# A change to a kernel

A Trainium2 kernel in raw Bass. Each change is traced through the code before it is run; then its result is given, and at the end why.

## The inputs

From the reference program:

~~~python
kernel_name = 'mk_gnn_resnorm_d1_gnn_r8_c74cbb'
_drawn_inputs = setup_inputs
def setup_inputs(seed: int=0):
    np.random.seed(seed)
    _w = jnp.asarray
    def _rec_inputs():
        import jax
        import jax.numpy as jnp
        _gk = jax.random.key(seed)
        x = -0.0003713 + 1 * jax.random.normal(jax.random.fold_in(_gk, 1), (6250, 256), jnp.float32)
        src = jax.random.randint(jax.random.fold_in(_gk, 2), (100000,), 0, 6250, jnp.int32)
        dst = jnp.minimum((6250 * jax.random.uniform(jax.random.fold_in(_gk, 3), (100000,)) ** 2.0).astype(jnp.int32), 49999)
        _o = jnp.argsort(dst, stable=True)
        src = src[_o]
        dst = dst[_o]
        edge_attr_64 = 0.000189758 + 1.00013 * jax.random.normal(jax.random.fold_in(_gk, 12), (100000, 64), jnp.float32)
        return (x, src, dst, edge_attr_64)
    x, src, dst, edge_attr_64 = _rec_inputs()
    def _L0_gnn_setup():
        import jax, jax.numpy as jnp
        import numpy as np
        N_NODES = 6250
        N_EDGES = 100000
        NODE_IN = 256
        EDGE_OUT = 64
        GLOBAL_IN = 128
        NODE_OUT = 256
        HIDDEN = 512
        N_GRAPHS = 64
        key = jax.random.key(seed)
        ks = jax.random.split(key, 8)
        x = jax.random.normal(ks[0], (N_NODES, NODE_IN), dtype=jnp.float32)
        edge_index = jax.random.randint(ks[1], (2, N_EDGES), 0, N_NODES, dtype=jnp.int64)
        edge_attr = jax.random.normal(ks[2], (N_EDGES, EDGE_OUT), dtype=jnp.float32)
        u = jax.random.normal(ks[3], (N_GRAPHS, GLOBAL_IN), dtype=jnp.float32)
        batch = jnp.sort(jax.random.randint(ks[4], (N_NODES,), 0, N_GRAPHS, dtype=jnp.int64))
        in_dim = NODE_IN + EDGE_OUT + GLOBAL_IN
        b1s = 1.0 / np.sqrt(in_dim)
        b2s = 1.0 / np.sqrt(HIDDEN)
        W1 = jax.random.uniform(ks[5], (in_dim, HIDDEN), dtype=jnp.float32, minval=-b1s, maxval=b1s)
        b1 = jnp.zeros((HIDDEN,), dtype=jnp.float32)
        W2 = jax.random.uniform(ks[6], (HIDDEN, NODE_OUT), dtype=jnp.float32, minval=-b2s, maxval=b2s)
        b2 = jnp.zeros((NODE_OUT,), dtype=jnp.float32)
        return {'x': x, 'edge_index': edge_index, 'edge_attr': edge_attr, 'u': u, 'batch': batch, 'W1': W1, 'b1': b1, 'W2': W2, 'b2': b2}
    _L0_gnn_all = _L0_gnn_setup()
    _L0_gnn_in = {k: v for k, v in _L0_gnn_all.items() if k in ('u', 'W1', 'b1', 'W2', 'b2')}
    del _L0_gnn_all
    return {'x': x, 'src': src, 'dst': dst, 'edge_attr_64': edge_attr_64, 'L0_gnn_u': _L0_gnn_in['u'], 'L0_gnn_W1': _L0_gnn_in['W1'], 'L0_gnn_b1': _L0_gnn_in['b1'], 'L0_gnn_W2': _L0_gnn_in['W2'], 'L0_gnn_b2': _L0_gnn_in['b2']}
def setup_inputs(seed=0):
    import zlib
    import numpy as np
    out = dict(_drawn_inputs(seed))
    spreads = {'L0_gnn_b1': (0.0, 0.1), 'L0_gnn_b2': (0.0, 0.1)}
    factors = {}
    for name, (base, spread) in spreads.items():
        noise = np.random.default_rng([zlib.crc32(name.encode()), seed]).standard_normal(out[name].shape)
        drawn = base * np.exp(spread * noise) if base else spread * noise
        out[name] = jnp.asarray(drawn.astype(out[name].dtype))
    for name, factor in factors.items():
        out[name] = (out[name] * factor).astype(out[name].dtype)
    return out
~~~

## The kernel

This version passes the check below. Parts that the changes do not touch are left out, as marked.

~~~python
from contextlib import ExitStack
import concourse.bass as bass
from concourse import mybir
F32 = mybir.dt.float32
BF16 = mybir.dt.bfloat16
I16 = mybir.dt.int16
I32 = mybir.dt.int32
U32 = mybir.dt.uint32
ALU = mybir.AluOpType
ACT = mybir.ActivationFunctionType
AX = mybir.AxisListType
P = 128
NODES, DIM = 6250, 256
EDGES, FEAT = 100000, 64
HID = 512
EPS = 1e-5
ROW = FEAT + 1
TILES = 5
UNITS = 4
FULL_COLS = EDGES // P
PART_ROWS = EDGES - FULL_COLS * P
PASS_TURNS = 17
TURNS = 2 * PASS_TURNS
GROUPS = [(0, 3), (3, 2)]
DIRECT = sum(count for _, count in GROUPS)
DIRECT_AT = [(0,), (1, 2), (3,), (4,)]
DIRECT_COLS = PASS_TURNS * DIRECT
POOL_COLS = FULL_COLS - DIRECT_COLS
N_END = TURNS * UNITS
END_COLS = POOL_COLS - N_END * TILES
END_UNITS = [TILES, TILES, TILES, END_COLS + 1 - 3 * TILES]
assert 0 < END_UNITS[3] <= TILES and len(END_UNITS) == UNITS and PART_ROWS > 0
ALL_UNITS = N_END + len(END_UNITS)
END_TILES = sum(END_UNITS[2:])
SRC_COLS = FULL_COLS + 1
FINAL_ORDER = [*range(END_UNITS[3], TILES), *range(END_UNITS[3])]
SUM_TABLE = TILES - 1
HALVES = [(0, 13), (13, 12), (25, 13), (38, 12)]
OH_COLS = 13
BANK_COLS = 512 // ROW
DUP = 256.0
NP = 125
COLS = NODES // NP
TABLE_ROWS = P * COLS
XPART = 112
KX = DIM // P
KH = HID // P
PASS_COLS = COLS // 2
DENSE_TURNS = COLS // 2
PLAIN_TURNS = TURNS - DENSE_TURNS
X_PIECES = 8
X_PIECE = COLS * DIM // X_PIECES
assert X_PIECES <= PLAIN_TURNS
CHUNKS = 5
CC = COLS // CHUNKS
CHUNK_STEPS = CC // 2
STEPS = COLS // 2
PAIR = 2 * CHUNK_STEPS
PAIRS = STEPS // PAIR
CHUNK_ROW = CC * ROW
NW = 2 * NP
SAME_SLOTS = 2
SUM_SLOTS = 1
OUT_SLOTS = 4
def build(nc, x, src, attr, u, w1, b1, w2, b2, out):
    tables = [nc.dram_tensor(f"table{j}", [TABLE_ROWS, ROW], F32, kind="Internal").ap()
# ... lines 67 to 70 left out
    out_v = out.rearrange("(p c) d -> p (c d)", p=NP)
    table_v = [t.rearrange("(p c) r -> p (c r)", p=P) for t in tables]
    ctx = ExitStack()
    with ctx:
        def sb(name, shape, dt=F32):
            return ctx.enter_context(nc.sbuf_tensor(name, shape, dt))
        def pb(name, shape, dt=F32):
            return ctx.enter_context(nc.psum_tensor(name, shape, dt))
        def sem(name):
            return ctx.enter_context(nc.semaphore(name))
# ... lines 81 to 90 left out
        hid_bias = sb("hid_bias", [P, KH])
        xs = sb("xs", [P, COLS * DIM])
        pre = sb("pre", [P, COLS * HID // P * NP])
        x_stage = [sb(f"x_stage{q}", [P, DIM]) for q in range(2)]
        xt = sb("xt", [P, KX, NP])
        partial = sb("partial", [P, TILES * CHUNK_ROW])
        rcount = sb("rcount", [P, CC])
        stats = sb("stats", [P, 2, 2, 6])
# ... lines 99 to 104 left out
        src_parts = w2s[:, :, :].rearrange("p k n -> p (k n)")[:, 0:POOL_COLS + 1].bitcast(BF16).rearrange(
            "p (s c) -> p s c", s=2)
        parts_unit = [sb(f"parts_unit{s}", [P, 2, TILES], BF16) for s in range(UNITS)]
        src_unit = [sb(f"src_unit{s}", [P, TILES]) for s in range(UNITS)]
        t_dup = sb("t_dup", [P, TILES])
        idx = [sb(f"idx{s}", [P, TILES], U32) for s in range(UNITS)]
        HALF = 2 * TILES
        PART_LEN = 3 * FEAT + 2
        A_PARTS = HALF * FEAT
        A_SAME = A_PARTS + HALF * PART_LEN
        A_PAY = A_SAME + TILES * P
        A_ZERO = A_PAY + UNITS * TILES * ROW
        A_IDENT = A_ZERO + P // 2
        A_END = max(A_IDENT + P // 2, 2 * (KH * NW + 2 * DIM + NW) + CHUNK_ROW)
# ... lines 119 to 122 left out
        same = [area[:, A_SAME + b * TILES * P // 2:A_SAME + (b + 1) * TILES * P // 2].bitcast(BF16)
                .rearrange("p (t e) -> p t e", e=P) for b in range(2)]
        payload = [area[:, A_PAY + s * TILES * ROW:A_PAY + (s + 1) * TILES * ROW].rearrange("p (t r) -> p t r", r=ROW)
                   for s in range(UNITS)]
        zeros = area[:, A_ZERO:A_IDENT].bitcast(BF16)
        ident_b = area[:, A_IDENT:A_IDENT + P // 2].bitcast(BF16)
        at = 0
        node_area = []
        for length in (KH * NW, 2 * DIM, NW, CHUNK_ROW // 2):
            node_area.append([area[:, at + b * length:at + (b + 1) * length] for b in range(2)])
            at += 2 * length
        h_s, z, aggt, _ = node_area
        acc = [sb("acc0", [P, CHUNK_ROW])[:, :], area[:, at - CHUNK_ROW:at]]
        assert at <= A_END
        src_i = pre[:, 0:SRC_COLS].bitcast(I32)
        w1u = pre[:, 1024:1024 + HID]
        raw = [acc[0][:, q * FEAT:(q + count) * FEAT].rearrange("p (t f) -> p t f", f=FEAT) for q, count in GROUPS]
        parts = [sb(f"parts{g}", [P, count, PART_LEN], BF16) for g, (_, count) in enumerate(GROUPS)]
        node_of = sb("node_of", [P, OH_COLS * P], I16)
        src_direct = sb("src_direct", [P, len(HALVES), DIRECT_COLS])
        direct_sum = partial[:, 0:PASS_COLS * ROW]
        onehot = [partial[:, at:at + cols * P // 2].bitcast(BF16)
                  for at, cols in ((PASS_COLS * ROW, HALVES[0][1]),
                                   (PASS_COLS * ROW + HALVES[0][1] * P // 2, HALVES[1][1]))]
        assert PASS_COLS * (ROW + P // 2) <= TILES * CHUNK_ROW
        ps = pb("ps", [P, 8 * 512])
        rows_p = ps[:, 0:TILES * P]
        sums_p = ps[:, 2 * 512:2 * 512 + TILES * ROW]
        bias_p = ps[:, 3 * 512:3 * 512 + KH]
        xt_p = ps[:, 3 * 512:3 * 512 + KX * NP]
        pre_p = ps[:, 3 * 512:3 * 512 + KH * NP]
        direct_p = [ps[:, (4 + g) * 512:(4 + g) * 512 + min(BANK_COLS, PASS_COLS - g * BANK_COLS) * ROW]
                    for g in range(-(-PASS_COLS // BANK_COLS))]
        h_p = [ps[:, 2 * b * 512:(2 * b + 2) * 512] for b in range(2)]
        y_p = [ps[:, (4 + b) * 512:(5 + b) * 512] for b in range(2)]
        aggt_p = [ps[0:FEAT, (6 + b) * 512:(6 + b) * 512 + NW] for b in range(2)]
        s_fill = sem("s_fill")
        s_src = sem("s_src")
        s_srcf = sem("s_srcf")
        s_const = sem("s_const")
        s_zero = sem("s_zero")
        s_table = [sem(f"s_table{j}") for j in range(TILES)]
        s_attr = sem("s_attr")
        s_attr_hi = sem("s_attr_hi")
        s_attr_rest = sem("s_attr_rest")
        s_attr_mid = sem("s_attr_mid")
        s_attr_lo = sem("s_attr_lo")
        s_tail0 = sem("s_tail0")
        s_tail = sem("s_tail")
        s_raw = [sem(f"s_raw{g}") for g in range(2)]
        s_hi = sem("s_hi")
        s_rest = sem("s_rest")
        s_mid = sem("s_mid")
        s_lo = sem("s_lo")
        s_direct = sem("s_direct")
        s_onehot = sem("s_onehot")
        s_used = sem("s_used")
        s_pass = sem("s_pass")
        s_pass_out = sem("s_pass_out")
        s_w = sem("s_w")
        s_w2 = sem("s_w2")
        s_bias_p = sem("s_bias_p")
        s_bias = sem("s_bias")
        s_x = sem("s_x")
        s_staged = sem("s_staged")
        s_rows = sem("s_rows")
        s_same = sem("s_same")
        s_sums = sem("s_sums")
        s_dup = sem("s_dup")
        s_idx = sem("s_idx")
        s_pay = sem("s_pay")
        s_sent = sem("s_sent")
        s_xstage = sem("s_xstage")
        s_xb = sem("s_xb")
# ... lines 197 to 199 left out
        s_pre = sem("s_pre")
        s_own = sem("s_own")
        s_own_dve = sem("s_own_dve")
        s_own_pe = sem("s_own_pe")
# ... lines 204 to 220 left out
        s_shift = sem("s_shift")
        s_out = sem("s_out")
        s_store = sem("s_store")
        s_stored = sem("s_stored")
        block = ctx.enter_context(nc.Block())
        @block.sync
        def _(sp):
            sp.wait_ge(s_fill, 1)
            with nc.allow_non_contiguous_dma(reason="one edge per partition"):
                sp.dma_start(src_i[:, 0:POOL_COLS], src_main[:, 0:POOL_COLS]).then_inc(s_src, 16)
                sp.dma_start(src_i[:, POOL_COLS + 1:SRC_COLS], src_main[:, POOL_COLS:FULL_COLS]).then_inc(s_src, 16)
                sp.dma_start(src_i[0:PART_ROWS, POOL_COLS:POOL_COLS + 1],
                             src[FULL_COLS * P:EDGES].rearrange("(p o) -> p o", o=1)).then_inc(s_src, 16)
            def load_attr(k):
                sp.dma_start(attr_raw.rearrange("p t f -> p (t f)"),
                             attr_main[:, bass.ds(k * (HALF * FEAT), HALF * FEAT)]).then_inc(s_attr, 16)
            def load_raw(i, g, first):
                q, count = GROUPS[g]
                sp.wait_ge(s_lo, i * 2 + (g + 1))
                sp.dma_start(raw[g].rearrange("p t f -> p (t f)"),
                             attr_main[:, bass.ds(first * FEAT + (POOL_COLS + q) * FEAT, count * FEAT)]
                             ).then_inc(s_raw[g], 16)
            load_attr(0)
            load_raw(0, 0, 0)
            load_raw(0, 1, 0)
            sp.wait_ge(s_attr_lo, 1)
            load_attr(1)
            for j in range(TILES):
                sp.wait_ge(s_table[j], 16)
            sp.dma_start(w1x[:, :, :], w1[0:DIM, :].rearrange("(k p) n -> p k n", p=P)).then_inc(s_w, 16)
            sp.dma_start(w1u, w1[DIM + FEAT:DIM + FEAT + P, :]).then_inc(s_w, 16)
            with nc.allow_non_contiguous_dma(reason="a vector down the partitions"):
                sp.dma_start(u_col[:, :], u[0, :].rearrange("(p o) -> p o", o=1)).then_inc(s_w, 16)
                sp.dma_start(b1_col[:, :], b1.rearrange("(k p) -> p k", p=P)).then_inc(s_w, 16)
            sp.dma_start(b2_all[:, :], b2.partition_broadcast(P)).then_inc(s_w, 16)
            sp.dma_start(w1e[:, :], w1[DIM:DIM + FEAT, :]).then_inc(s_w2, 16)
            def turn(i, first):
                if first is not None:
                    load_raw(i + 1, 0, first)
                sp.wait_ge(s_attr_lo, i * 2 + 2)
                load_attr(i * 2 + 2)
                if first is not None:
                    load_raw(i + 1, 1, first)
                    sp.wait_ge(s_attr_lo, i * 2 + 3)
                    load_attr(i * 2 + 3)
            with sp.Fori(0, X_PIECES) as i:
                turn(i, i * DIRECT + DIRECT)
                for lo, hi in ((0, XPART), (XPART, NP)):
                    sp.dma_start(xs[lo:hi, bass.ds(i * X_PIECE, X_PIECE)],
                                 x_v[lo:hi, bass.ds(i * X_PIECE, X_PIECE)]).then_inc(s_x, 16)
            with sp.Fori(X_PIECES, PASS_TURNS - 1) as i:
                turn(i, i * DIRECT + DIRECT)
            with sp.Fori(PASS_TURNS - 1, TURNS - 1) as i:
                turn(i, i * DIRECT + DIRECT - DIRECT_COLS)
            turn(TURNS - 1, None)
            sp.wait_ge(s_tail0, 1)
            full = (END_TILES - 1) * FEAT
            at = (N_END + 2) * TILES * FEAT
            tail = attr_raw.rearrange("p t f -> p (t f)")
            sp.dma_start(tail[:, 0:full], attr_main[:, at:at + full]).then_inc(s_tail, 16)
            sp.dma_start(tail[0:PART_ROWS, full:full + FEAT], attr[FULL_COLS * P:EDGES, :]).then_inc(s_tail, 16)
            sp.wait_ge(s_staged, 2 * ALL_UNITS)
            sp.dma_start(w2s[:, :, :], w2.rearrange("(k p) n -> p k n", p=P)).then_inc(s_w2, 16)
            for j in FINAL_ORDER:
                uses = 1 + N_END + sum(j < tiles for tiles in END_UNITS) + (2 if j == SUM_TABLE else 0)
                sp.wait_ge(s_table[j], 16 * uses)
                sp.dma_start(partial[:, j * CHUNK_ROW:(j + 1) * CHUNK_ROW],
                             table_v[j][:, 0:CHUNK_ROW]).then_inc(s_part0[j], 16)
            def store_step(g, b):
                sp.wait_ge(s_out, g * 2 + 2)
                for lo, hi in ((0, XPART), (XPART, NP)):
                    sp.dma_start(out_v[lo:hi, bass.ds(g * (2 * DIM), 2 * DIM)],
                                 z[b][lo:hi, :]).then_inc(s_store, 16)
                sp.wait_ge(s_store, g * 32 + 32)
                sp.sem_inc(s_stored, 1)
            sp.sem_inc(s_stored, 2)
            with sp.Fori(0, PAIRS) as m:
                for s in range(PAIR):
                    store_step(m * PAIR + s, s % 2)
            for g in range(PAIRS * PAIR, STEPS):
                store_step(g, g % 2)
        @block.gpsimd
        def _(pool):
            nc.gpsimd.iota(src_i[:, POOL_COLS:POOL_COLS + 1], pattern=[[0, 1]], base=NODES,
                           channel_multiplier=1)
            nc.gpsimd.iota(spare_i[:, :], pattern=[[0, 1]], base=NODES, channel_multiplier=1).then_inc(s_fill, 1)
            pool.sem_inc(s_sent, OUT_SLOTS - 1)
            nc.gpsimd.iota(node_of[:, :].rearrange("p (c n) -> p c n", n=P), pattern=[[1, OH_COLS], [COLS, P]], base=0,
                           channel_multiplier=0).then_inc(s_const, 1)
            nc.gpsimd.memset(eps_col[:, :], EPS).then_inc(s_const, 1)
            nc.gpsimd.memset(ident[:, :], 0.0).then_inc(s_const, 1)
            nc.gpsimd.memset(same_weight[:, :], 1.0).then_inc(s_const, 1)
            pool.wait_ge(s_const, 4)
            nc.gpsimd.affine_select(out=ident[:, :], in_=ident[:, :], compare_op=ALU.not_equal, fill=1.0,
                                    base=0, pattern=[[-1, P]], channel_multiplier=1).then_inc(s_const, 1)
            nc.gpsimd.affine_select(out=same_weight[:, :], in_=same_weight[:, :], compare_op=ALU.is_ge, fill=DUP,
                                    base=0, pattern=[[-1, P]], channel_multiplier=1).then_inc(s_const, 1)
            pool.wait_ge(s_zero, 1)
            for j in range(TILES):
                pool.dma_start(table_v[j].rearrange("p (k w) -> p k w", k=CHUNKS),
                               partial[:, 0:CHUNK_ROW].unsqueeze(1).to_broadcast([P, CHUNKS, CHUNK_ROW])
                               ).then_inc(s_table[j], 16)
            def scatter_unit(n, s, passes, tiles=TILES):
                pool.wait_ge(s_idx, n + (1 + OUT_SLOTS))
                for j in range(tiles):
                    extra = passes if j == SUM_TABLE else 0
                    pool.wait_ge(s_table[j], n * 16 + 16 * (1 + extra))
                    pool.sem_inc(s_own, 1)
                    pool.indirect_dma_start(
                        out=tables[j], out_offset=bass.IndirectOffsetOnAxis(ap=idx[s][:, j:j + 1], axis=0),
                        in_=payload[s][:, j, :], in_offset=None, compute_op=ALU.add,
                        engine_sem=s_sent if j == tiles - 1 else None).then_inc(s_table[j], 16)
            def scatter_turns(first, end, passes):
                with pool.Fori(first, end) as i:
                    for s in range(UNITS):
                        scatter_unit(i * UNITS + s, s, passes)
            def add_pass(h, units):
                pool.wait_ge(s_pass_out, (h + 1) * len(direct_p))
                pool.wait_ge(s_table[SUM_TABLE], 16 * (1 + units + h))
                at = h * PASS_COLS * ROW
                pool.dma_start(table_v[SUM_TABLE][:, at:at + PASS_COLS * ROW], direct_sum,
                               accum_op=ALU.add).then_inc(s_table[SUM_TABLE], 16)
            scatter_turns(0, PASS_TURNS, 0)
            add_pass(0, PASS_TURNS * UNITS)
            scatter_turns(PASS_TURNS, 2 * PASS_TURNS, 1)
            add_pass(1, TURNS * UNITS)
            for s, tiles in enumerate(END_UNITS):
                scatter_unit(N_END + s, s, 2, tiles)
            def add_tables(k, b):
                pool.wait_ge(s_aggt_p, k * CHUNK_STEPS + CHUNK_STEPS)
                for j in range(1, TILES):
                    if j > 1:
                        pool.wait_ge(s_acc, (k - 1) * (TILES - 1) + (j - 1))
                    nc.gpsimd.tensor_tensor(acc[b], partial[:, 0:CHUNK_ROW] if j == 1 else acc[b],
                                            partial[:, j * CHUNK_ROW:(j + 1) * CHUNK_ROW],
                                            ALU.add).then_inc(s_acc, 1)
            def load_chunk(k):
                if k > 1:
                    pool.wait_ge(s_acc, (k - 1) * (TILES - 1))
                for j in range(TILES):
                    pool.dma_start(partial[:, j * CHUNK_ROW:(j + 1) * CHUNK_ROW],
                                   table_v[j][:, bass.ds(k * CHUNK_ROW, CHUNK_ROW)]).then_inc(s_part, 16)
            pool.wait_ge(s_acc0, TILES - 1)
            for k in range(1, CHUNKS):
                load_chunk(k)
                pool.wait_ge(s_part, k * (16 * TILES))
                add_tables(k, k % 2)
        @block.scalar
        def _(act):
            act.sem_inc(s_pay, SUM_SLOTS)
            act.sem_inc(s_xt, 1)
            act.wait_ge(s_srcf, 4)
            def stage(n, s, tiles=TILES):
                act.wait_ge(s_idx, n + 1)
                first = n * TILES
                nc.scalar.copy(src_unit[s][:, 0:tiles], srcf[:, bass.ds(first, tiles)]).then_inc(s_staged, 1)
                nc.scalar.copy(parts_unit[s][:, :, 0:tiles], src_parts[:, :, bass.ds(first, tiles)]).then_inc(s_staged, 1)
            def evacuate(n, s, tiles=TILES):
                act.wait_ge(s_sent, n + 1)
                act.wait_ge(s_sums, n + (1 + SAME_SLOTS))
                nc.scalar.copy(payload[s][:, 0:tiles, :], sums_p[:, 0:tiles * ROW].rearrange("p (t r) -> p t r", r=ROW)
                               ).then_inc(s_pay, 1)
            def stage_x(d, q):
                act.wait_ge(s_xb, d + 1)
                act.wait_ge(s_xt_p, d + 1)
                nc.scalar.copy(x_stage[q][0:NP, :], xs[0:NP, bass.ds(d * DIM, DIM)]).then_inc(s_xstage, 1)
            def save_xt(d):
                act.wait_ge(s_xt_p, d + 3)
                act.wait_ge(s_pre_p, d + 1)
                nc.scalar.copy(xt[:, :, :], xt_p.rearrange("p (k n) -> p k n", n=NP)).then_inc(s_xt, 1)
            def attr_high(k, a, tiles=HALF, first=False):
                if tiles == HALF:
                    act.wait_ge(s_attr, k * 16 + 16)
                else:
                    act.wait_ge(s_tail, 2 * 16)
                if not first:
                    act.wait_ge(s_sums, k * 2)
                nc.scalar.copy(attr_parts[a][:, 0:tiles, 0:FEAT], attr_raw[:, 0:tiles, :]).then_inc(s_attr_hi, 1)
            def attr_middle(k, a, tiles=HALF):
                act.wait_ge(s_attr_rest, k + 1)
                nc.scalar.copy(attr_parts[a][:, 0:tiles, FEAT + 2:2 * FEAT + 2],
                               attr_raw[:, 0:tiles, :]).then_inc(s_attr_mid, 1)
            def high_part(i, g, used):
                act.wait_ge(s_raw[g], i * 16 + 16)
                act.wait_ge(s_used, used)
                nc.scalar.copy(parts[g][:, :, 0:FEAT], raw[g]).then_inc(s_hi, 1)
            def middle_part(i, g):
                act.wait_ge(s_rest, i * 2 + (g + 1))
                nc.scalar.copy(parts[g][:, :, FEAT + 2:2 * FEAT + 2], raw[g]).then_inc(s_mid, 1)
            def turn(i, d, last=False):
                n = i * UNITS
                stage(n + 1, 1)
                if d is not None:
                    stage_x(d, 0)
                attr_high(i * 2 + 1, 1)
                evacuate(n, 0)
                if d is not None:
                    save_xt(d)
                attr_middle(i * 2 + 1, 1)
                stage(n + 2, 2)
                high_part(i, 1, i * (2 * DIRECT) + 2 * DIRECT)
                evacuate(n + 1, 1)
                middle_part(i, 1)
                stage(n + 3, 3)
                if d is not None:
                    stage_x(d + 1, 1)
                attr_high(i * 2 + 2, 0)
                evacuate(n + 2, 2)
                if d is not None:
                    save_xt(d + 1)
                attr_middle(i * 2 + 2, 0)
                stage(n + 4, 0)
                if not last:
                    high_part(i + 1, 0, i * (2 * DIRECT) + 2 * (DIRECT + GROUPS[0][1]))
                evacuate(n + 3, 3)
                if not last:
                    middle_part(i + 1, 0)
            def save_pass(h):
                act.wait_ge(s_pass, h + 1)
                if h == 1:
                    act.wait_ge(s_table[SUM_TABLE], 16 * (2 + PASS_TURNS * UNITS))
                at = 0
                for bank in direct_p:
                    n = bank.shape[1]
                    nc.scalar.copy(direct_sum[:, at:at + n], bank).then_inc(s_pass_out, 1)
                    at += n
            stage(0, 0)
            attr_high(0, 0, first=True)
            high_part(0, 0, 2 * DIRECT)
            attr_middle(0, 0)
            middle_part(0, 0)
            with act.Fori(0, PLAIN_TURNS) as i:
                turn(i, None)
            act.wait_ge(s_x, 2 * 16 * X_PIECES)
            with act.Fori(PLAIN_TURNS, PASS_TURNS) as i:
                turn(i, i * 2 - 2 * PLAIN_TURNS)
            save_pass(0)
            with act.Fori(PASS_TURNS, TURNS - 1) as i:
                turn(i, i * 2 - 2 * PLAIN_TURNS)
            turn(TURNS - 1, COLS - 2, last=True)
            save_pass(1)
            for s, tiles in enumerate(END_UNITS):
                if s + 1 < len(END_UNITS):
                    stage(N_END + s + 1, s + 1, END_UNITS[s + 1])
                if s == 0:
                    attr_high(2 * TURNS + 1, 1, END_TILES)
                    attr_middle(2 * TURNS + 1, 1, END_TILES)
                evacuate(N_END + s, s, tiles)
            act.sem_inc(s_aggt, 2)
            def save_aggt(g, b):
                act.wait_ge(s_aggt_p, g + (1 + PAIR))
                act.wait_ge(s_h_p, g + 1)
                nc.scalar.copy(aggt[b][0:FEAT, :], aggt_p[b]).then_inc(s_aggt, 1)
            def relu(g, b):
                act.wait_ge(s_hsum, g * 2 + (2 + 4))
                nc.scalar.activation(h_s[b], h_s[b], ACT.Relu).then_inc(s_h, 1)
            def normalize(g, b):
                act.wait_ge(s_mv, g * 2 + 2)
                nc.scalar.activation(std[0:NP, b, :], mv[0:NP, b, :, 1], ACT.Sqrt,
                                     bias=eps_col[0:NP, :]).then_inc(s_std, 1)
                act.wait_ge(s_shift, g + 1)
                for c in range(2):
                    nc.scalar.activation(z[b][0:NP, c * DIM:(c + 1) * DIM], z[b][0:NP, c * DIM:(c + 1) * DIM],
                                         ACT.Identity, scale=rstd[0:NP, b, c:c + 1],
                                         bias=shift[0:NP, b, c:c + 1]).then_inc(s_out, 1)
            def step(g, b, left=STEPS):
                if left > 2:
                    save_aggt(g + 2, b)
                if left > 1:
                    relu(g + 1, 1 - b)
                normalize(g, b)
            save_aggt(0, 0)
            save_aggt(1, 1)
            relu(0, 0)
            with act.Fori(0, PAIRS) as m:
                for s in range(PAIR):
                    step(m * PAIR + s, s % 2)
# ... lines 498 to 500 left out
        def _(pe):
# ... lines 502 to 507 left out
            def spread(n, s, tiles=TILES):
                pe.wait_ge(s_staged, n * 2 + 2)
                pe.wait_ge(s_same, n + SAME_SLOTS)
                for t in range(tiles):
                    for part in range(2):
                        last = nc.tensor.matmul(rows_p[:, t * P:(t + 1) * P],
                                                parts_unit[s][:, part, t:t + 1].to_broadcast([P, P]), ident_b,
                                                start=(part == 0), stop=(part == 1))
                last.then_inc(s_rows, 1)
            def add_up(n, s, half, tiles=TILES):
                pe.wait_ge(s_same, n + (1 + SAME_SLOTS))
                pe.wait_ge(s_pay, n + 1)
                if s % 2 == 0:
                    pe.wait_ge(s_attr_lo, half + 1)
                for t in range(tiles):
                    edges = same[s % 2][:, t, :]
                    row = attr_parts[s // 2][:, s % 2 * TILES + t, :]
                    nc.tensor.matmul(sums_p[:, t * ROW:(t + 1) * ROW], edges, row[:, 0:ROW], start=True, stop=False)
                    for low in range(2):
                        part_at = FEAT + 2 + low * FEAT
                        last = nc.tensor.matmul(sums_p[:, t * ROW:t * ROW + FEAT], edges,
                                                row[:, part_at:part_at + FEAT], start=False, stop=(low == 1))
                last.then_inc(s_sums, 1)
            def transpose_x(d, q):
                pe.wait_ge(s_xstage, d + 1)
                pe.wait_ge(s_pre, d + 1)
                for k in range(KX):
                    last = nc.tensor.transpose(xt_p[:, k * NP:(k + 1) * NP], x_stage[q][0:NP, k * P:(k + 1) * P],
                                               ident[0:NP, 0:NP])
                last.then_inc(s_xt_p, 1)
            def first_layer_x(d):
                pe.wait_ge(s_xt, d + 2)
                for k in range(KH):
                    for c in range(KX):
                        last = nc.tensor.matmul(pre_p[:, k * NP:(k + 1) * NP], w1x[:, c, k * P:(k + 1) * P],
                                                xt[:, c, :], start=(c == 0), stop=(c == KX - 1))
                last.then_inc(s_pre_p, 1)
            def open_pass():
                for bank in direct_p:
                    nc.tensor.matmul(bank, zeros, zeros[:, 0:1].to_broadcast([P, bank.shape[1]]),
                                     start=True, stop=False)
            def close_pass():
                for bank in direct_p:
                    last = nc.tensor.matmul(bank, zeros, zeros[:, 0:1].to_broadcast([P, bank.shape[1]]),
                                            start=False, stop=True)
                last.then_inc(s_pass, 1)
            def direct_tile(i, q):
                g = int(q >= GROUPS[1][0])
                t = q - GROUPS[g][0]
                pe.wait_ge(s_lo, i * 2 + (g + 1 + 2))
                for h in range(2):
                    first, count = HALVES[h]
                    pe.wait_ge(s_onehot, i * (2 * DIRECT) + (2 * q + h + 1))
                    for c in range(count):
                        bank, at = (first + c) // BANK_COLS, (first + c) % BANK_COLS * ROW
# ... lines 563 to 565 left out
                        for low in range(2):
                            part_at = FEAT + 2 + low * FEAT
                            last = nc.tensor.matmul(direct_p[bank][:, at:at + FEAT], nodes,
                                                    parts[g][:, t, part_at:part_at + FEAT], start=False, stop=False)
                    last.then_inc(s_used, 1)
            def turn(i, d):
                n = i * UNITS
                for s in range(UNITS):
                    add_up(n + s, s, i * 2 + s // 2)
                    spread(n + s + 1, (s + 1) % UNITS)
                    if d is not None and s % 2 == 0:
                        transpose_x(d + s // 2, s // 2)
                    for q in DIRECT_AT[s]:
                        direct_tile(i, q)
                    if d is not None and s % 2 == 0:
                        first_layer_x(d + s // 2)
# ... lines 582 to 587 left out
            for k in range(KH):
                last = nc.tensor.matmul(bias_p[:, k:k + 1], w1u[:, k * P:(k + 1) * P], u_col[:, :],
                                        start=True, stop=True)
            last.then_inc(s_bias_p, 1)
            pe.wait_ge(s_bias, 1)
            with pe.Fori(PLAIN_TURNS, PASS_TURNS) as i:
                turn(i, i * 2 - 2 * PLAIN_TURNS)
            close_pass()
            pe.wait_ge(s_pass_out, len(direct_p))
            open_pass()
            with pe.Fori(PASS_TURNS, 2 * PASS_TURNS) as i:
# ... lines 599 to 604 left out
            pe.wait_ge(s_pay, ALL_UNITS + SUM_SLOTS)
            pe.wait_ge(s_pre, COLS + 1)
            pe.wait_ge(s_pass_out, 2 * len(direct_p))
            pe.wait_ge(s_w2, 2 * 16)
            pe.sem_inc(s_h_p, 2)
            pe.sem_inc(s_y, 2)
            def transpose_means(g, b, s):
                pe.wait_ge(s_aggt, g + 1)
                pe.sem_inc(s_own_pe, 1)
                means = acc[s // CHUNK_STEPS % 2].rearrange("p (c r) -> p c r", r=ROW)
                for c in range(2):
                    last = nc.tensor.transpose(aggt_p[b][:, c * NP:(c + 1) * NP],
                                               means[0:NP, s % CHUNK_STEPS * 2 + c, 0:FEAT], ident[0:NP, 0:NP])
                last.then_inc(s_aggt_p, 1)
            def first_layer_edges(g, b):
                pe.wait_ge(s_aggt, g + 3)
                pe.wait_ge(s_hsum, g * 2 + 2)
                for k in range(KH):
                    at = k // 2 * 512 + k % 2 * NW
                    last = nc.tensor.matmul(h_p[b][:, at:at + NW], w1e[:, k * P:(k + 1) * P],
                                            aggt[b][0:FEAT, :], start=True, stop=True)
                last.then_inc(s_h_p, 1)
            def second_layer(g, b):
                pe.wait_ge(s_h, g + 1)
                pe.wait_ge(s_z, g * 2 + 2)
                for c in range(2):
                    for k in range(KH):
                        at = k * NW + c * NP
                        last = nc.tensor.matmul(y_p[b][0:NP, c * DIM:(c + 1) * DIM], h_s[b][:, at:at + NP],
                                                w2s[:, k, :], start=(k == 0), stop=(k == KH - 1))
                last.then_inc(s_y, 1)
            def step(m, s, left=STEPS):
                g = m * PAIR + s
                b = s % 2
                if left > 2:
                    ahead = s + 2
                    if ahead % CHUNK_STEPS == 0:
                        pe.wait_ge(s_agg, m * 2 + (ahead // CHUNK_STEPS + 1))
                    transpose_means(g + 2, b, ahead)
                if left > 1:
                    first_layer_edges(g + 1, 1 - b)
                second_layer(g, b)
# ... lines 647 to 656 left out
        def _(dve):
# ... lines 658 to 660 left out
            dve.sem_inc(s_pre, 1)
            nc.vector.memset(partial[:, 0:CHUNK_ROW], 0.0).then_inc(s_zero, 1)
            dve.sem_inc(s_lo, 2)
            nc.vector.memset(zeros, 0.0).then_inc(s_direct, 1)
# ... lines 665 to 674 left out
            for h, (first, _) in enumerate(HALVES):
                nc.vector.tensor_scalar(src_direct[:, h, :], srcf[:, POOL_COLS + 1:SRC_COLS], float(-first), None,
                                        ALU.add).then_inc(s_direct, 1)
            dve.wait_ge(s_direct, 9)
            dve.wait_ge(s_const, 6)
            nc.vector.tensor_copy(ident_b, ident[:, :]).then_inc(s_direct, 1)
            def weigh(n, s, tiles=TILES):
                b = s % 2
                dve.wait_ge(s_rows, n + 1)
                dve.wait_ge(s_sums, n + 1)
                for t in range(tiles):
                    last = nc.vector.scalar_tensor_tensor(same[b][:, t, :], rows_p[:, t * P:(t + 1) * P],
                                                          src_unit[s][:, t:t + 1], same_weight[:, :],
                                                          ALU.is_equal, ALU.mult)
                last.then_inc(s_same, 1)
            def choose_rows(n, s, tiles=TILES):
                dve.wait_ge(s_pay, n + (1 + SUM_SLOTS))
                nc.vector.tensor_scalar(t_dup[:, 0:tiles].unsqueeze(2), payload[s][:, 0:tiles, FEAT:ROW], DUP,
                                        spare_row[:, 0:1], ALU.is_ge, ALU.mult).then_inc(s_dup, 1)
                dve.wait_ge(s_dup, n + 1)
                nc.vector.tensor_tensor(idx[s][:, 0:tiles], t_dup[:, 0:tiles], src_unit[s][:, 0:tiles],
                                        ALU.max).then_inc(s_idx, 1)
            def add_b2(d, q):
                dve.wait_ge(s_xstage, d + 1)
                nc.vector.tensor_tensor(xs[0:NP, bass.ds(d * DIM, DIM)], x_stage[q][0:NP, :], b2_all[0:NP, :],
                                        ALU.add).then_inc(s_xb, 1)
            def save_pre(d):
                dve.wait_ge(s_pre_p, d + 2)
                nc.vector.tensor_tensor(pre[:, bass.ds(d * (KH * NP), KH * NP)].rearrange("p (k n) -> p k n", n=NP),
                                        pre_p.rearrange("p (k n) -> p k n", n=NP),
                                        hid_bias[:, :].unsqueeze(2).to_broadcast([P, KH, NP]),
                                        ALU.add).then_inc(s_pre, 1)
            def attr_rest(k, a, tiles=HALF):
                dve.wait_ge(s_attr_hi, k + 1)
                nc.vector.tensor_tensor(attr_raw[:, 0:tiles, :], attr_raw[:, 0:tiles, :],
                                        attr_parts[a][:, 0:tiles, 0:FEAT], ALU.subtract).then_inc(s_attr_rest, 1)
            def attr_low(k, a, tiles=HALF):
                dve.wait_ge(s_attr_mid, k + 1)
                nc.vector.tensor_tensor(attr_parts[a][:, 0:tiles, 2 * FEAT + 2:PART_LEN], attr_raw[:, 0:tiles, :],
                                        attr_parts[a][:, 0:tiles, FEAT + 2:2 * FEAT + 2],
                                        ALU.subtract).then_inc(s_attr_lo, 1)
            def rest(i, g):
                dve.wait_ge(s_hi, i * 2 + (g + 1))
                nc.vector.tensor_tensor(raw[g], raw[g], parts[g][:, :, 0:FEAT], ALU.subtract).then_inc(s_rest, 1)
            def low_part(i, g):
                dve.wait_ge(s_mid, i * 2 + (g + 1))
                nc.vector.tensor_tensor(parts[g][:, :, 2 * FEAT + 2:3 * FEAT + 2], raw[g],
                                        parts[g][:, :, FEAT + 2:2 * FEAT + 2], ALU.subtract).then_inc(s_lo, 1)
            def find_nodes(i, q, first, h0):
                for h in range(2):
                    n = HALVES[h0 + h][1] * P
                    dve.wait_ge(s_used, i * (2 * DIRECT) + (2 * q + h + 2 * DIRECT - 1))
                    nc.vector.tensor_scalar(onehot[h][:, 0:n], node_of[:, 0:n],
                                            src_direct[:, h0 + h, bass.ds(first + q, 1)], None,
                                            ALU.is_equal).then_inc(s_onehot, 1)
            def turn(i, d, first, h0=0, last=False):
                n = i * UNITS
                for s in range(UNITS):
                    weigh(n + s, s)
                    find_nodes(i, DIRECT_AT[s][0], first, h0)
                    if s % 2 == 0:
                        k, a = i * 2 + (s // 2 + 1), 1 - s // 2
                        attr_rest(k, a)
                        if d is not None:
                            add_b2(d + s // 2, s // 2)
                        attr_low(k, a)
                    else:
                        k, g = (i, 1) if s == 1 else (i + 1, 0)
                        if g or not last:
                            rest(k, g)
                        if d is not None:
                            save_pre(d + s // 2)
                        if g or not last:
                            low_part(k, g)
                    for q in DIRECT_AT[s][1:]:
                        find_nodes(i, q, first, h0)
                    choose_rows(n + s, s)
# ... lines 752 to 758 left out
            dve.wait_ge(s_bias_p, 1)
            nc.vector.tensor_tensor(hid_bias[:, :], bias_p, b1_col[:, :], ALU.add).then_inc(s_bias, 1)
            dve.wait_ge(s_bias, 1)
            with dve.Fori(PLAIN_TURNS, PASS_TURNS) as i:
# ... lines 763 to 765 left out
            turn(TURNS - 1, COLS - 2, DIRECT_COLS - DIRECT, 2, last=True)
            dve.wait_ge(s_attr_lo, 2 * TURNS + 1)
            nc.vector.memset(attr_raw[:, END_TILES - 1, :], 0.0).then_inc(s_tail0, 1)
            for s, tiles in enumerate(END_UNITS):
# ... lines 770 to 776 left out
            def part(j):
                return partial[:, j * CHUNK_ROW:(j + 1) * CHUNK_ROW]
            def chunk_means(k, b):
                rows = acc[b].rearrange("p (c r) -> p c r", r=ROW)
                nc.vector.tensor_scalar(rcount[:, :].unsqueeze(2), rows[:, :, FEAT:ROW], 1.0, None,
                                        ALU.max).then_inc(s_rc, 1)
                dve.wait_ge(s_rc, k * 2 + 1)
                nc.vector.reciprocal(rcount[:, :], rcount[:, :]).then_inc(s_rc, 1)
                dve.wait_ge(s_rc, k * 2 + 2)
                nc.vector.tensor_tensor(rows[:, :, 0:FEAT], rows[:, :, 0:FEAT],
                                        rcount[:, :].unsqueeze(2).to_broadcast([P, CC, FEAT]),
                                        ALU.mult).then_inc(s_agg, 1)
            def hidden_sum(g, b):
                dve.wait_ge(s_h_p, g + 3)
                dve.wait_ge(s_y, g + 1)
                both = pre[:, bass.ds(g * (2 * KH * NP), 2 * KH * NP)].rearrange("p (c k n) -> p k c n", c=2, n=NP)
                for r in range(2):
                    nc.vector.tensor_tensor(
                        h_s[b][:, r * 2 * NW:(r + 1) * 2 * NW].rearrange("p (k c n) -> p k c n", k=2, c=2),
                        h_p[b][:, r * 512:r * 512 + 2 * NW].rearrange("p (k c n) -> p k c n", k=2, c=2),
                        both[:, 2 * r:2 * r + 2, :, :], ALU.add).then_inc(s_hsum, 1)
            def layer_norm(g, b):
                dve.wait_ge(s_y, g + 3)
                dve.wait_ge(s_stored, g + 1)
                for c in range(2):
                    nc.vector.tensor_tensor(z[b][0:NP, c * DIM:(c + 1) * DIM], y_p[b][0:NP, c * DIM:(c + 1) * DIM],
                                            xs[0:NP, bass.ds(g * (2 * DIM) + c * DIM, DIM)],
                                            ALU.add).then_inc(s_z, 1)
                dve.wait_ge(s_z, g * 2 + (2 + 4))
                for c in range(2):
# ... lines 807 to 816 left out
            def step(m, s, left=STEPS):
                g = m * PAIR + s
                if left > 1:
                    hidden_sum(g + 1, (s + 1) % 2)
                if s % CHUNK_STEPS == 1 and left > CHUNK_STEPS:
                    k = s // CHUNK_STEPS + 1
                    dve.wait_ge(s_acc, (m * 2 + k) * (TILES - 1))
                    chunk_means(m * 2 + k, k % 2)
                layer_norm(g, s % 2)
            a, b, *others = FINAL_ORDER
            dve.wait_ge(s_part0[a], 16)
            dve.wait_ge(s_part0[b], 16)
            nc.vector.tensor_tensor(acc[0], part(a), part(b), ALU.add).then_inc(s_acc0, 1)
            for n, j in enumerate(others):
                dve.wait_ge(s_part0[j], 16)
                dve.wait_ge(s_acc0, n + 1)
                nc.vector.tensor_tensor(acc[0], acc[0], part(j), ALU.add).then_inc(s_acc0, 1)
            dve.wait_ge(s_acc0, TILES - 1)
            chunk_means(0, 0)
# ... lines 836 to 841 left out
_INS = ["x", "src", "edge_attr_64", "L0_gnn_u", "L0_gnn_W1", "L0_gnn_b1", "L0_gnn_W2", "L0_gnn_b2"]
def kernel(**inputs):
# ... lines 844 to 849 left out
    for name in _INS:
        a = _np.ascontiguousarray(inputs[name])
        arrays[f"in_{name}"] = a
        args.append(nc.dram_tensor(f"in_{name}", a.shape, _mybir.dt.from_np(a.dtype), kind="ExternalInput").ap())
    out = nc.dram_tensor("out_0", (NODES, DIM), F32, kind="ExternalOutput").ap()
# ... lines 855 to 858 left out
~~~

## The check

Each version is built for the chip and then run in the instruction-level simulator with its race detector on. The run must end, and the outputs must be finite and agree with the reference within bounds. A version can fail by a data race, a semaphore race, a deadlock, NaN or inf, wrong values, a read of memory that it has not written, or a refusal by the build. The simulator fills memory that was never written with NaN and refuses most reads of bytes that still belong to an earlier tile.

## Change 1, to the kernel above

~~~diff
--- before.py
+++ after.py
@@ -34,6 +34,12 @@
 END_TILES = sum(END_UNITS[2:])
 SRC_COLS = FULL_COLS + 1
 FINAL_ORDER = [*range(END_UNITS[3], TILES), *range(END_UNITS[3])]
+EARLY = 3
+LATE_PIECES = 5
+LATE_FROM = UNITS - 1
+FIRST_TABLES = [[(s * TILES + j) % EARLY if s < LATE_FROM else j for j in range(TILES)] for s in range(UNITS)]
+ZERO_DMAS = [1 if j < EARLY else LATE_PIECES for j in range(TILES)]
+BEFORE = [ZERO_DMAS[j] + sum(tiles.count(j) for tiles in FIRST_TABLES) - UNITS for j in range(TILES)]
 SUM_TABLE = TILES - 1
 HALVES = [(0, 13), (13, 12), (25, 13), (38, 12)]
 OH_COLS = 13
@@ -245,8 +251,23 @@
             load_raw(0, 1, 0)
             sp.wait_ge(s_attr_lo, 1)
             load_attr(1)
-            for j in range(TILES):
+            def zero_table(j):
+                width = COLS * ROW // LATE_PIECES
+                for piece in range(LATE_PIECES):
+                    if piece >= 2:
+                        sp.wait_ge(s_table[j], 16 * (piece - 1))
+                    sp.dma_start(table_v[j][:, piece * width:(piece + 1) * width],
+                                 partial[:, 0:width]).then_inc(s_table[j], 16)
+            for j in range(EARLY):
                 sp.wait_ge(s_table[j], 16)
+            zero_table(EARLY)
+            load_raw(1, 0, DIRECT)
+            sp.wait_ge(s_attr_lo, 2)
+            load_attr(2)
+            zero_table(EARLY + 1)
+            load_raw(1, 1, DIRECT)
+            sp.wait_ge(s_attr_lo, 3)
+            load_attr(3)
             sp.dma_start(w1x[:, :, :], w1[0:DIM, :].rearrange("(k p) n -> p k n", p=P)).then_inc(s_w, 16)
             sp.dma_start(w1u, w1[DIM + FEAT:DIM + FEAT + P, :]).then_inc(s_w, 16)
             with nc.allow_non_contiguous_dma(reason="a vector down the partitions"):
@@ -263,11 +284,14 @@
                     load_raw(i + 1, 1, first)
                     sp.wait_ge(s_attr_lo, i * 2 + 3)
                     load_attr(i * 2 + 3)
-            with sp.Fori(0, X_PIECES) as i:
-                turn(i, i * DIRECT + DIRECT)
+            def load_x(i):
                 for lo, hi in ((0, XPART), (XPART, NP)):
                     sp.dma_start(xs[lo:hi, bass.ds(i * X_PIECE, X_PIECE)],
                                  x_v[lo:hi, bass.ds(i * X_PIECE, X_PIECE)]).then_inc(s_x, 16)
+            load_x(0)
+            with sp.Fori(1, X_PIECES) as i:
+                turn(i, i * DIRECT + DIRECT)
+                load_x(i)
             with sp.Fori(X_PIECES, PASS_TURNS - 1) as i:
                 turn(i, i * DIRECT + DIRECT)
             with sp.Fori(PASS_TURNS - 1, TURNS - 1) as i:
@@ -282,7 +306,7 @@
             sp.wait_ge(s_staged, 2 * ALL_UNITS)
             sp.dma_start(w2s[:, :, :], w2.rearrange("(k p) n -> p k n", p=P)).then_inc(s_w2, 16)
             for j in FINAL_ORDER:
-                uses = 1 + N_END + sum(j < tiles for tiles in END_UNITS) + (2 if j == SUM_TABLE else 0)
+                uses = BEFORE[j] + N_END + sum(j < tiles for tiles in END_UNITS) + (2 if j == SUM_TABLE else 0)
                 sp.wait_ge(s_table[j], 16 * uses)
                 sp.dma_start(partial[:, j * CHUNK_ROW:(j + 1) * CHUNK_ROW],
                              table_v[j][:, 0:CHUNK_ROW]).then_inc(s_part0[j], 16)
@@ -316,31 +340,40 @@
             nc.gpsimd.affine_select(out=same_weight[:, :], in_=same_weight[:, :], compare_op=ALU.is_ge, fill=DUP,
                                     base=0, pattern=[[-1, P]], channel_multiplier=1).then_inc(s_const, 1)
             pool.wait_ge(s_zero, 1)
-            for j in range(TILES):
+            for j in range(EARLY):
                 pool.dma_start(table_v[j].rearrange("p (k w) -> p k w", k=CHUNKS),
                                partial[:, 0:CHUNK_ROW].unsqueeze(1).to_broadcast([P, CHUNKS, CHUNK_ROW])
                                ).then_inc(s_table[j], 16)
+            def scatter(s, t, j, last):
+                pool.sem_inc(s_own, 1)
+                pool.indirect_dma_start(
+                    out=tables[j], out_offset=bass.IndirectOffsetOnAxis(ap=idx[s][:, t:t + 1], axis=0),
+                    in_=payload[s][:, t, :], in_offset=None, compute_op=ALU.add,
+                    engine_sem=s_sent if last else None).then_inc(s_table[j], 16)
             def scatter_unit(n, s, passes, tiles=TILES):
                 pool.wait_ge(s_idx, n + (1 + OUT_SLOTS))
                 for j in range(tiles):
                     extra = passes if j == SUM_TABLE else 0
-                    pool.wait_ge(s_table[j], n * 16 + 16 * (1 + extra))
-                    pool.sem_inc(s_own, 1)
-                    pool.indirect_dma_start(
-                        out=tables[j], out_offset=bass.IndirectOffsetOnAxis(ap=idx[s][:, j:j + 1], axis=0),
-                        in_=payload[s][:, j, :], in_offset=None, compute_op=ALU.add,
-                        engine_sem=s_sent if j == tiles - 1 else None).then_inc(s_table[j], 16)
+                    pool.wait_ge(s_table[j], n * 16 + 16 * (BEFORE[j] + extra))
+                    scatter(s, j, j, j == tiles - 1)
+            done = list(ZERO_DMAS)
+            for s in range(UNITS):
+                pool.wait_ge(s_idx, s + (1 + OUT_SLOTS))
+                for t, j in enumerate(FIRST_TABLES[s]):
+                    pool.wait_ge(s_table[j], 16 * done[j])
+                    scatter(s, t, j, t == TILES - 1)
+                    done[j] += 1
             def scatter_turns(first, end, passes):
                 with pool.Fori(first, end) as i:
                     for s in range(UNITS):
                         scatter_unit(i * UNITS + s, s, passes)
             def add_pass(h, units):
                 pool.wait_ge(s_pass_out, (h + 1) * len(direct_p))
-                pool.wait_ge(s_table[SUM_TABLE], 16 * (1 + units + h))
+                pool.wait_ge(s_table[SUM_TABLE], 16 * (BEFORE[SUM_TABLE] + units + h))
                 at = h * PASS_COLS * ROW
                 pool.dma_start(table_v[SUM_TABLE][:, at:at + PASS_COLS * ROW], direct_sum,
                                accum_op=ALU.add).then_inc(s_table[SUM_TABLE], 16)
-            scatter_turns(0, PASS_TURNS, 0)
+            scatter_turns(1, PASS_TURNS, 0)
             add_pass(0, PASS_TURNS * UNITS)
             scatter_turns(PASS_TURNS, 2 * PASS_TURNS, 1)
             add_pass(1, TURNS * UNITS)
@@ -438,7 +471,7 @@
             def save_pass(h):
                 act.wait_ge(s_pass, h + 1)
                 if h == 1:
-                    act.wait_ge(s_table[SUM_TABLE], 16 * (2 + PASS_TURNS * UNITS))
+                    act.wait_ge(s_table[SUM_TABLE], 16 * (BEFORE[SUM_TABLE] + PASS_TURNS * UNITS + 1))
                 at = 0
                 for bank in direct_p:
                     n = bank.shape[1]
~~~

### Trace

1. The hunks, in order.
- Constants: `EARLY = 3`, `LATE_PIECES = 5`, `LATE_FROM = 3`, plus `FIRST_TABLES`, `ZERO_DMAS` and `BEFORE`.
- sync, start: waits on `s_table[0..2]` only. `zero_table(3)` and `zero_table(4)` write those tables from `partial[:, 0:width]` and increment `s_table[3]` and `s_table[4]`. Turn 0's loads are unrolled between and after them.
- sync, x: `load_x(0)`, then a loop from 1.
- sync, end: `uses` starts from `BEFORE[j]`.
- gpsimd: zeroes tables 0..2 only. Units 0..3 are unrolled over `FIRST_TABLES`. Later waits use `BEFORE`, and `scatter_turns` starts at 1.
- scalar: `save_pass(1)` waits with `BEFORE[SUM_TABLE]`.

2. Constants by hand. `FIRST_TABLES` is [0,1,2,0,1], [2,0,1,2,0], [1,2,0,1,2], [0,1,2,3,4]. Uses per table are 6, 6, 6, 1, 1, which sum to 20. `ZERO_DMAS` is [1,1,1,5,5]. `BEFORE` is [3,3,3,2,2]. `SUM_TABLE` is defined below these lines, but none of them reads it.

3. Do the scatter waits match the increments? At unit 4, table 0 has 1 + 6 = 7 DMAs and the wait asks for 4 + 3 = 7. Table 4 has 5 + 1 = 6 and the wait asks for 4 + 2 = 6. After unit 67, table 4 has 5 + 1 + 64 = 70, and `add_pass(0, 68)` waits for 2 + 68 + 0 = 70. The pass makes 71. Unit 68 waits for 68 + 2 + 1 = 71, and `save_pass(1)` waits for 2 + 68 + 1 = 71. After unit 135 and the second pass, table 4 has 70 + 1 + 68 + 1 = 140, and the first end unit waits for 136 + 2 + 2 = 140. `END_COLS` is 696 - 680 = 16, so `END_UNITS` is [5,5,5,2]. Three end units use table 4, giving 143 = 2 + 136 + 3 + 2 in `uses`. Table 0 ends at 7 + 132 + 4 = 143 = 3 + 136 + 4. All of these agree.

4. In units 0..3, does each scatter wait for the previous DMA on its table? `done` starts at `ZERO_DMAS` and grows by one after each scatter. Unit 0 has t=0 on table 0 at 16 and t=3 on table 0 at 32. Unit 3 waits for 16 * 5 = 80 on tables 3 and 4. Each wait asks for the full count of everything issued to that table, so accumulates into one table never overlap. The final sum adds all five tables, so moving a tile to another table keeps the total.

5. Payload slots are subtler. `s_sent` starts at 3, and `evacuate(4, 0)` waits `s_sent >= 5`, which means unit 1 has been issued. It needs unit 0's DMAs complete, which rests on unit 1's table waits. Unit 0 last uses tables 2, 0, 1 at t=2, 3, 4. Unit 1's first three waits, on tables 2, 0, 1, cover exactly those, and t=0 and t=1 were covered inside unit 0. Unit 2 begins 1, 2, 0 and covers unit 1's t=2, 3, 4. Unit 3's tables 0, 1, 2 cover unit 2's last three. Unit 4 waits on all five tables. `idx[s]` has the same cover, so this rotation holds.

6. Who fills the zeros that sync reads? `width` is 50 * 65 / 5 = 650 = `CHUNK_ROW`, the range of the VectorE memset with `s_zero`. Sync passes `s_table[0] >= 16`, met by a gpsimd DMA issued after `pool.wait_ge(s_zero, 1)`, so the bytes are written. Five pieces cover all 3250 columns of each table. The one-hot area starts at column 1625 of `partial` and is disjoint. `save_pass(0)` overwrites columns 0..1624. By then gpsimd has waited for 80 on both late tables in unit 3, and the scalar engine has waited on later `s_sent` values.

7. Can the new order on sync hang? `load_raw(1, 0, 5)` needs `s_lo >= 3`; the initial 2 plus group 0's low part gives it (that VectorE prologue call is left out; the scalar queue shows its partner `middle_part(0, 0)`). `s_attr_lo >= 2` needs `attr_middle(1, 1)`, after `evacuate(0, 0)`, where `s_sent` is already 3. `s_attr_lo >= 3` needs `load_attr(2)`, already issued, and `evacuate(2, 2)` at `s_sent >= 3`. Units 0..2 need only tables 0..2. Table 4's zeroing is issued before any wait that needs unit 3. The w1 loads move later; the printed uses are after the plain turns, and the PE's wait for `s_w` is in left-out lines. No cycle appears.

8. x and attribute loads. `load_x(0)` plus the loop 1..7 gives 8 pieces, 16 DMAs and 256 increments, equal to `2 * 16 * X_PIECES`. The unrolled loads carry `first = 5` and k = 2, 3, the same values as turn 0 before. DMA from SBUF to DRAM on sync needs no cast or accumulate, so it is legal.

9. Now the waits inside `zero_table`: `if piece >= 2: sp.wait_ge(s_table[j], 16 * (piece - 1))`, with every piece doing `.then_inc(s_table[j], 16)`. For j = 3, pieces 0 and 1 are issued with no wait between them. Piece 2 then waits for 16 while 32 increments are under way. What meets that wait? Either all 16 of piece 0, all 16 of piece 1, or a mixture such as 8 and 8. Piece 3 waits for 32 with 48 issued, and piece 4 for 48 with 64 issued. The same happens for j = 4.

10. Does the shared sync queue order the two completions? The Trainium skill's page "DMA: Bandwidth & Descriptors" says completion is not FIFO per issuing engine, that each SDMA engine posts its own increment, and that two DMAs in flight on one semaphore can pass a wait before the earlier one has landed. The queue therefore does not close it.

11. Is data harmed? Pieces write disjoint columns and only read `partial`, and consumers wait for the full 80. No bytes race. The wait is a throttle whose satisfaction is nevertheless ambiguous, and the check names semaphore races apart from data races. Elsewhere these printed DMA waits ask for full totals: `s_store` at `g * 32 + 32`, `s_part` at `k * (16 * TILES)`, one `s_part0[j]` per table. The new intermediate threshold breaks that pattern.

12. Could gpsimd's increments also meet those sync waits? Its first scatter into table 3 waits for 80, which needs piece 4 issued after sync's wait for 48. That part is ordered, so only the pieces compete with one another.

13. Weighing. Counts, slot reuse, zero coverage and progress all close. The remaining fault is the wait for 16 with two 16-increments outstanding on `s_table[3]`, met early on every schedule and repeated for table 4. Values would likely be right if a run went on. The forecast is a semaphore race at the first throttling wait in `zero_table`; the doubt is whether the detector treats same-queue DMAs as ordered.

Verdict before the run: it fails with a semaphore race (chance of passing: 30 in 100).

### Result

The version failed with a semaphore race.

~~~text
SemaphoreRace: SP (I-69) waits for semaphore $108 s_table3 >= 16, which can be met by SP (I-66) (incremented it to 16) and also by SP (I-67) (incremented it to 32): on hardware the wait may pass after either.
~~~

## Trying a fix

Step 9 found this fault. The message's `s_table3 >= 16` is the piece 2 wait inside `zero_table(3)`; SP I-66 and I-67 are pieces 0 and 1, whose increments carry the count to 16 and 32. Every throttling wait there, for both late tables, must count all pieces already issued.

~~~diff
--- before.py
+++ after.py
@@ -255,6 +255,6 @@
                 width = COLS * ROW // LATE_PIECES
                 for piece in range(LATE_PIECES):
-                    if piece >= 2:
-                        sp.wait_ge(s_table[j], 16 * (piece - 1))
+                    if piece and piece % 2 == 0:
+                        sp.wait_ge(s_table[j], 16 * piece)
                     sp.dma_start(table_v[j][:, piece * width:(piece + 1) * width],
                                  partial[:, 0:width]).then_inc(s_table[j], 16)
~~~

Pieces 0 and 1 are issued, the wait asks for their full 32, pieces 2 and 3 follow, and the next wait asks for 64. Each later increment is ordered after the wait, so no threshold has two possible setters. At most two pieces stay in flight, and five pieces still make 80 for gpsimd. Both waits are met by issued DMAs, so they cannot deadlock. The remaining risk is a fault in the unrolled order that the first race hid. Chance of passing: 88 in 100.

The patched version stopped with an error in the simulator.

~~~text
RuntimeError: Attempt to update semaphore #108 s_table3 in software dma but it must start at 0 and instead its value is 80
~~~

### A second try, on top of the first

The first fault is gone and a second one that it hid now shows. All five pieces of `zero_table(3)` land, so `s_table3` is 5 * 16 = 80 when unit 3's scatter, gpsimd's first DMA on that semaphore, is issued. The message says that a software DMA must find its semaphore at 0. The Trainium skill's page "DMA: Bandwidth & Descriptors" likewise asks for a dedicated semaphore that is 0 at first DMA use. The change set this off by moving the zeroing of tables 3 and 4 to sync's hardware DMAs on the semaphores that gpsimd keeps using. The repair needs separate semaphores for sync's pieces. Gpsimd's first scatter into each late table then waits for 80 there, and `ZERO_DMAS` is 0 for both, so `BEFORE` becomes [3,3,3,-3,-3] and every later wait follows. Table 4 has the same slip.

~~~diff
--- before.py
+++ after.py
@@ -39,5 +39,5 @@
 LATE_FROM = UNITS - 1
 FIRST_TABLES = [[(s * TILES + j) % EARLY if s < LATE_FROM else j for j in range(TILES)] for s in range(UNITS)]
-ZERO_DMAS = [1 if j < EARLY else LATE_PIECES for j in range(TILES)]
+ZERO_DMAS = [1 if j < EARLY else 0 for j in range(TILES)]
 BEFORE = [ZERO_DMAS[j] + sum(tiles.count(j) for tiles in FIRST_TABLES) - UNITS for j in range(TILES)]
 SUM_TABLE = TILES - 1
@@ -169,4 +169,5 @@
         s_zero = sem("s_zero")
         s_table = [sem(f"s_table{j}") for j in range(TILES)]
+        s_late = [sem(f"s_late{j}") for j in range(EARLY, TILES)]
         s_attr = sem("s_attr")
         s_attr_hi = sem("s_attr_hi")
@@ -256,7 +257,7 @@
                 for piece in range(LATE_PIECES):
                     if piece and piece % 2 == 0:
-                        sp.wait_ge(s_table[j], 16 * piece)
+                        sp.wait_ge(s_late[j - EARLY], 16 * piece)
                     sp.dma_start(table_v[j][:, piece * width:(piece + 1) * width],
-                                 partial[:, 0:width]).then_inc(s_table[j], 16)
+                                 partial[:, 0:width]).then_inc(s_late[j - EARLY], 16)
             for j in range(EARLY):
                 sp.wait_ge(s_table[j], 16)
@@ -361,5 +362,8 @@
                 pool.wait_ge(s_idx, s + (1 + OUT_SLOTS))
                 for t, j in enumerate(FIRST_TABLES[s]):
-                    pool.wait_ge(s_table[j], 16 * done[j])
+                    if done[j]:
+                        pool.wait_ge(s_table[j], 16 * done[j])
+                    else:
+                        pool.wait_ge(s_late[j - EARLY], 16 * LATE_PIECES)
                     scatter(s, t, j, t == TILES - 1)
                     done[j] += 1
~~~

Gpsimd's first scatter into tables 3 and 4 now finds `s_table` at 0, and its wait for 80 on `s_late` still covers all zeroing. At unit 4 the wait is 16 * (4 - 3) = 16, matching one DMA. `add_pass(0, 68)` asks for 65 DMAs, `save_pass(1)` for 66, and table 4's final `uses` is 138, all equal to what is issued. The risks are the two extra semaphores, the negative constant in a loop expression and any fault beyond unit 3. Chance of passing: 86 in 100.

The patched version passed the check.

The pass confirms both repairs together, though not on a chip: waits for the full 32 and 64, and `s_late` apart from `s_table`. It cures both faults and keeps `FIRST_TABLES`, the five pieces and the unrolled loads. Given up is the rolling overlap of the old thresholds: pieces 2 and 3 start only after pieces 0 and 1 have landed, and piece 4 only after pieces 2 and 3. No run tested the pairing alone to the end. `zero_table` serves both late tables, so no other printed place needs mending.

## Why change 1 failed

The rule that decides the first fault is that a wait must not be satisfiable by either of two unordered increments. The message applies it, and the Trainium skill's DMA page supplies the reason: completion is not FIFO per issuing engine.

The second fault has its own rule: a software DMA needs a semaphore that is 0 at its first use. The simulator enforces it and the same page states it. Hardware DMAs from sync had used the late tables' semaphores before gpsimd did.

Before the change gpsimd alone incremented each `s_table[j]`, so its first DMA there found 0, and each later one waited for the full count.

By the code, the first fault is one that only the checker objects to. The wait merely throttled: the pieces write disjoint columns and only read `partial`, and the first scatter into either late table waited for all five. An early pass would only issue a piece sooner. Chip behaviour is not run.

The trace in hindsight. Steps 9 and 10 found the first fault, and step 11's reading of the wait as a harmless throttle stands on the code. The result settles step 13's doubt for this wait: the detector does not treat the increments of these two DMAs on the SP queue as ordered. But step 13 is wrong to call this the one remaining fault. Step 8 asked only whether sync may issue the zeroing, not whether gpsimd may then use the same semaphore, and the trace missed that second fault. The recounts of the failing version hold: `BEFORE` [3,3,3,2,2], 70 and 71 around the first pass, 143 at the end, 256 for `s_x`. Step 7 rested on a left-out VectorE prologue call and left-out PE waits for `s_w`. Neither message tests the slot rotation or progress, but the patched version keeps `FIRST_TABLES` and the unrolled loads and passed the check.

To carry over. When a change throttles a run of DMAs with a lagging wait on their shared semaphore, compare each threshold with the total issued before it; a threshold below that total is safe only where each DMA that it does not count is ordered after the ones that it counts, and a shared queue does not give that order. When it moves DMAs to another engine, check also that a software DMA still finds its semaphore at 0 at first use.
